# A change to a kernel

A Trainium2 kernel in raw Bass. Each change is traced through the code before it is run; then its result is given, and at the end why.

## The inputs

From the reference program:

~~~python
kernel_name = 'mk_seq_preln_d1_jaxref_r4_629980'
_drawn_inputs = setup_inputs
def setup_inputs(seed: int=0):
    np.random.seed(seed)
    _w = jnp.asarray
    def _L0_attn_setup():
        import jax, jax.numpy as jnp
        import numpy as np
        HID = 512
        HEADS = 16
        HD = HID // HEADS
        EPS = 1e-06
        def _heads(x, b, s):
            return x.reshape(b, s, HEADS, HD).transpose(0, 2, 1, 3)
        key = jax.random.key(seed)
        ks = jax.random.split(key, 9)
        s = 1.0 / np.sqrt(HID)
        return {'hidden_states': jax.random.normal(ks[0], (4, 1024, HID), jnp.float32), 'q_w': jax.random.normal(ks[1], (HID, HID), jnp.float32) * s, 'q_b': jnp.zeros((HID,), jnp.float32), 'k_w': jax.random.normal(ks[2], (HID, HID), jnp.float32) * s, 'k_b': jnp.zeros((HID,), jnp.float32), 'v_w': jax.random.normal(ks[3], (HID, HID), jnp.float32) * s, 'v_b': jnp.zeros((HID,), jnp.float32), 'o_w': jax.random.normal(ks[4], (HID, HID), jnp.float32) * s, 'o_b': jnp.zeros((HID,), jnp.float32)}
    _L0_attn_in = _L0_attn_setup()
    def _L0_ffn_setup():
        import math
        import jax, jax.numpy as jnp
        import numpy as np
        NUM_EXPERTS = 8
        TOP_K = 2
        CAP_FACTOR = 1.25
        D_MODEL = 512
        D_HIDDEN = 2048
        B, S = (4, 512)
        key = jax.random.key(seed)
        ks = jax.random.split(key, 6)
        x = jax.random.normal(ks[0], (B, S, D_MODEL), dtype=jnp.float32)
        gating_w = jax.random.normal(ks[1], (D_MODEL, NUM_EXPERTS), dtype=jnp.float32) * (1.0 / math.sqrt(D_MODEL))
        w1 = jax.random.normal(ks[2], (NUM_EXPERTS, D_MODEL, D_HIDDEN), dtype=jnp.float32) * (1.0 / math.sqrt(D_MODEL))
        b1 = jnp.zeros((NUM_EXPERTS, D_HIDDEN), dtype=jnp.float32)
        w2 = jax.random.normal(ks[3], (NUM_EXPERTS, D_HIDDEN, D_MODEL), dtype=jnp.float32) * (1.0 / math.sqrt(D_HIDDEN))
        b2 = jnp.zeros((NUM_EXPERTS, D_MODEL), dtype=jnp.float32)
        return {'x': x, 'gating_w': gating_w, 'w1': w1, 'b1': b1, 'w2': w2, 'b2': b2}
    _L0_ffn_in = _L0_ffn_setup()
    _d = {'L0_attn_hidden_states': _L0_attn_in['hidden_states'], 'L0_attn_q_w': _L0_attn_in['q_w'], 'L0_attn_q_b': _L0_attn_in['q_b'], 'L0_attn_k_w': _L0_attn_in['k_w'], 'L0_attn_k_b': _L0_attn_in['k_b'], 'L0_attn_v_w': _L0_attn_in['v_w'], 'L0_attn_v_b': _L0_attn_in['v_b'], 'L0_attn_o_w': _L0_attn_in['o_w'], 'L0_attn_o_b': _L0_attn_in['o_b'], 'L0_ffn_gating_w': _L0_ffn_in['gating_w'], 'L0_ffn_w1': _L0_ffn_in['w1'], 'L0_ffn_b1': _L0_ffn_in['b1'], 'L0_ffn_w2': _L0_ffn_in['w2'], 'L0_ffn_b2': _L0_ffn_in['b2']}
    _x0 = _d['L0_attn_hidden_states']
    _d['L0_attn_hidden_states'] = jax.random.normal(jax.random.fold_in(jax.random.key(seed), 1), (4, 1024, 512), dtype=_x0.dtype)
    del _x0
    return _d
def setup_inputs(seed=0):
    import zlib
    import numpy as np
    out = dict(_drawn_inputs(seed))
    spreads = {'L0_attn_q_b': (0.0, 0.685),
     'L0_attn_k_b': (0.0, 0.8),
     'L0_attn_v_b': (0.0, 0.1),
     'L0_attn_o_b': (0.0, 0.1),
     'L0_ffn_b1': (0.0, 0.1),
     'L0_ffn_b2': (0.0, 0.1)}
    factors = {'L0_attn_q_w': 3.376}
    for name, (base, spread) in spreads.items():
        noise = np.random.default_rng([zlib.crc32(name.encode()), seed]).standard_normal(out[name].shape)
        drawn = base * np.exp(spread * noise) if base else spread * noise
        out[name] = jnp.asarray(drawn.astype(out[name].dtype))
    for name, factor in factors.items():
        out[name] = (out[name] * factor).astype(out[name].dtype)
    return out
~~~

## The kernel

This version passes the check below. Parts that the changes do not touch are left out, as marked.

~~~python
from contextlib import ExitStack
import concourse.bass as bass
from concourse import mybir
F32 = mybir.dt.float32
F32R = mybir.dt.float32r
I32 = mybir.dt.int32
ALU = mybir.AluOpType
ACT = mybir.ActivationFunctionType
AX = mybir.AxisListType
P = 128
HEAD_DIM = 32
LN_EPS = 1e-5
# ... lines 13 to 17 left out
def moe_block(nc, x_in, wq_t, bq, wk_t, bk, wv_t, bv, wo_t, bo, gate_w, w1, b1, w2, b2, out):
    B, S, D = x_in.shape
    E, _, HID = w1.shape
    T = B * S
    NT = S // P
    KC = D // P
    G = KC
# ... lines 25 to 44 left out
    with ctx:
        def sb(name, shape, dt=F32, scope=ctx):
            return scope.enter_context(nc.sbuf_tensor(name, shape, dt))
        def sem(name):
            return ctx.enter_context(nc.semaphore(name))
        bank = [ctx.enter_context(nc.psum_tensor(f"bank{i}", [P, 512], F32)) for i in range(8)]
        stage = sb("stage", [P, 2, 2048])
# ... lines 52 to 57 left out
        whi, wlo = {}, {}
        for c in "kvq":
            whi[c], wlo[c] = sa(f"w{c}_hi", [P, KC, D], F32R), sa(f"w{c}_lo", [P, KC, D], F32R)
        xt_hi = sa("xt_hi", [P, KC, S], F32R)
        xt_lo = sa("xt_lo", [P, KC, S], F32R)
        whi["o"], wlo["o"] = sa("wo_hi", [P, KC, D], F32R), sa("wo_lo", [P, KC, D], F32R)
        xb = sa("xb", [P, NT, D])
        qp = sa("qp", [P, KC, S])
        xn = sa("xn", [P, 2, D])
# ... lines 67 to 70 left out
        qt = sa("qt", [P, 512])
        qe = sa("qe", [P, 512])
# ... lines 73 to 75 left out
        bqt = sa("bqt", [P, KC])
        kvd = sa("kvd", [P, G, P + HPG])
        at = sa("at", [P, 2, D])
        at_hi = sa("at_hi", [P, 2, KC, P], F32R)
        at_lo = sa("at_lo", [P, 2, KC, P], F32R)
        x1 = sa("x1", [P, 2, D])
        x1n = sa("x1n", [P, 2, D])
        nt = sa("nt", [P, KC, P])
        gw = sa("gw", [P, KC, E])
# ... lines 85 to 118 left out
        st_landed = [n_(f"st_landed{i}") for i in range(2)]
        small_landed = n_("small_landed")
# ... lines 121 to 124 left out
        st_hi, st_lo = n_("st_hi"), n_("st_lo")
        stats_done, mv_done, ve_done, rstd_done = n_("stats_done"), n_("mv_done"), n_("ve_done"), n_("rstd_done")
        xn_done, bo_added = n_("xn_done"), n_("bo_added")
        xt_full, xt_hi_done, xt_lo_done = n_("xt_full"), n_("xt_hi_done"), n_("xt_lo_done")
# ... lines 129 to 133 left out
        q_full, qt_done, qm_done, qe_done, qp_done = n_("q_full"), n_("qt_done"), n_("qm_done"), n_("qe_done"), n_("qp_done")
# ... lines 135 to 137 left out
        stats2_done, mv2_done, ve2_done, rstd2_done, x1n_done = n_("stats2_done"), n_("mv2_done"), n_("ve2_done"), n_("rstd2_done"), n_("x1n_done")
        x1n_stored = [n_(f"x1n_stored{i}") for i in range(2)]
        nt_full, nt_done = n_("nt_full"), n_("nt_done")
        lg_full = n_("lg_full")
        route = n_("route")
        lg_exp_in, lg_exp = n_("lg_exp_in"), n_("lg_exp")
        cnt_done, cum_full = n_("cnt_done"), n_("cum_full")
        cum_read, rec_done = n_("cum_read"), n_("rec_done")
        ids_done = n_("ids_done")
        scattered = [n_(f"scattered{i}") for i in range(4)]
        recs_free = n_("recs_free")
        phase_a = n_("phase_a")
        pb = ExitStack()
        LEAD = 4
        STEPS = LEAD + NT + 6
        W1_STEPS = [j if j < RING else j + 1 for j in range(PAIRS)]
        W = P + HPG
# ... lines 155 to 160 stand in the diff
        planned, plan_ready = n_("planned"), n_("plan_ready")
        def carry(eng):
            eng.sem_inc(carrier, 1)
        def tiles_of(eng, e):
            e_ = slice(e, e + 1) if isinstance(e, int) else bass.ds(e, 1)
            return (eng.value_load(plan[0:1, EXTRA, e_], min_val=0, max_val=TPE - 1),
                    eng.value_load(plan[0:1, BEFORE, e_], min_val=0, max_val=E * TPE))
        def staged(eng, n):
            eng.wait_ge(st_landed[n % 2], 16 * (n // 2 + 1))
        def alloc_b():
            names = {}
            b = lambda name, shape, dt=F32: names.__setitem__(name, sb(name, shape, dt, pb))
            b("w1_hi", [P, KC, HID], F32R)
            b("w1_lo", [P, KC, HID], F32R)
# ... lines 175 to 178 left out
            b("et_hi", [P, KC, TT], F32R)
            b("et_lo", [P, KC, TT], F32R)
# ... lines 181 to 194 left out
        stage1 = stage[:].rearrange("p a (b c) -> p (a b) c", c=1024)
# ... lines 196 to 211 left out
        ctx.enter_context(pb)
        h_bank = bank[0:4]
        et_bank = bank[4:6]
        y_bank = bank[6:8]
        LAG = 2
        block = ctx.enter_context(nc.Block())
        @block.sync
        def _(sp):
            def load_x(b, i):
                sp.dma_start(xb[:, i, :], xrows[b, i] if isinstance(b, int) else
                             xrows[bass.ds(b, 1), i].rearrange("a p d -> (a p) d")).then_inc(x_landed[i], 16)
# ... lines 223 to 245 stand in the diff
                sp.dma_start(out[T + r * P:T + (r + 1) * P, :], zrow[:]).then_inc(zrow_stored, 16)
            sp.dma_start(table.rearrange("(p s) c -> p s c", p=P), tabinit[:]).then_inc(tab_stored, 16)
            def load_w1(e, j):
                sp.wait_ge(w1_ready, PAIRS * e + j + 1)
                w1v = w1[e] if isinstance(e, int) else w1[bass.ds(e, 1)].rearrange("a d h -> (a d) h")
                sp.dma_start(stage1[:, j % RING, :].rearrange("p (c h) -> p c h", c=KC),
                             w1v[:, 256 * j:256 * (j + 1)].rearrange("(c p) h -> p c h", p=P)) \
                    .then_inc(w1_landed[j % RING], 16)
            def load_w2(e, j):
                sp.wait_ge(w2_ready, PAIRS * e + j + 1)
                w2v = w2[e] if isinstance(e, int) else w2[bass.ds(e, 1)].rearrange("a h d -> (a h) d")
# ... lines 257 to 259 left out
            def batch(b, last):
                for i in range(NT):
# ... lines 262 to 274 left out
                    sp.wait_ge(x1n_done, v + 1)
                    sp.dma_start(normed_t[bass.ds(b, 1), i].rearrange("a p d -> (a p) d"), x1n[:, i % 2, :]) \
                        .then_inc(x1n_stored[i % 2], 16)
            sp.wait_ge(st_lo, 4)
# ... lines 279 to 298 left out
            def tile_loads(g, n, following):
                sp.wait_ge(adds_done, g + 1)
                load_tab_s(n)
                if following is not None:
# ... lines 303 to 330 left out
        def _(pool):
# ... lines 332 to 335 left out
            nc.gpsimd.iota(tabinit_i[:], [[1, SLOTS // P]], base=0, channel_multiplier=SLOTS // P).then_inc(ids_done, 1)
            nc.gpsimd.iota(tok_id[:], [[P, T // P]], base=0, channel_multiplier=1).then_inc(ids_done, 1)
            nc.gpsimd.iota(ei[:], [[1, E]], base=0, channel_multiplier=0).then_inc(ids_done, 1)
            pool.wait_ge(const_set, 4)
            nc.gpsimd.affine_select(out=ident[:], in_=ident[:], compare_op=ALU.not_equal, fill=1.0, base=0,
                                    pattern=[[-1, P]], channel_multiplier=1).then_inc(const_done, 1)
            nc.gpsimd.affine_select(out=headmask[:], in_=headmask[:], compare_op=ALU.is_ge, fill=0.0, base=0,
                                    pattern=[[-HEAD_DIM, HPG], [0, HEAD_DIM]], channel_multiplier=1).then_inc(mask_cut, 1)
            nc.gpsimd.affine_select(out=upper[:], in_=upper[:], compare_op=ALU.is_ge, fill=0.0, base=-1,
                                    pattern=[[1, P]], channel_multiplier=-1).then_inc(const_done, 1)
            pool.wait_ge(mask_cut, 1)
            nc.gpsimd.affine_select(out=headmask[:], in_=headmask[:], compare_op=ALU.is_ge, fill=0.0,
                                    base=HEAD_DIM - 1, pattern=[[HEAD_DIM, HPG], [0, HEAD_DIM]],
                                    channel_multiplier=-1).then_inc(const_done, 1)
            pool.wait_ge(small_landed, 80)
            def norm_scale(v, done, var, tmp_, out_, step_done, ready):
                pool.wait_ge(done, v + 1)
                carry(pool)
                nc.gpsimd.tensor_scalar(tmp_, var, LN_EPS, None, ALU.add).then_inc(step_done, 1)
                pool.wait_ge(step_done, v + 1)
                nc.gpsimd.tensor_tensor(out_, tmp_, nhalf[:], ALU.pow).then_inc(ready, 1)
            def steps(a, n, first=0):
                for s in range(first, STEPS):
                    i = s - LEAD
                    if due(a, i):
                        norm_scale(NT * a + i, mv_done, mv[:, i % 2, 1:2], ve[:, i % 2:i % 2 + 1],
                                   rstd[:, i % 2:i % 2 + 1], ve_done, rstd_done)
                    i = s - LEAD - 1
                    if due(a, i):
                        pool.wait_ge(xn_done, NT * a + i + 1)
                        nc.gpsimd.tensor_tensor(xb[:, i, :], xb[:, i, :], bob[:], ALU.add).then_inc(bo_added, 1)
                    i = s - 2
                    if due(n, i):
                        norm_scale(NT * n + i, mv2_done, mv2[:, 1:2], ve2[:], rstd2[:], ve2_done, rstd2_done)
                if n is not None:
                    scatter(n)
            def scatter(b):
                for c in range(TOP_K):
                    pool.wait_ge(rec_done, TOP_K * b + c + 1)
                    carry(pool)
                    for i in range(NT):
                        nc.gpsimd.indirect_dma_start(
                            out=table, out_offset=bass.IndirectOffsetOnAxis(ap=slot_i[:, c, i:i + 1], axis=0),
                            in_=rec[:, c, i, :], in_offset=None, bounds_check=SLOTS - 1, oob_is_err=False,
                        ).then_inc(scattered[(NT * c + i) % 4], 16)
                for q in range(4):
                    pool.wait_ge(scattered[q], 16 * (TOP_K * NT // 4) * (b + 1))
                pool.sem_inc(recs_free, 1)
            pool.sem_inc(recs_free, 1)
            pool.wait_ge(tab_stored, 16)
            steps(0, None, LEAD)
            with pool.Fori(0, B - 1) as b:
                steps(b + 1, b)
            steps(None, B - 1)
            pool.wait_ge(zrow_stored, 64)
            for i in range(2):
                pool.wait_ge(x1n_stored[i], 16 * (T // P // 2 + 1))
                pool.wait_ge(x1_stored[i], 16 * (T // P // 2 + 1))
            pool.drain().then_inc(phase_a, 1)
            def gather(g):
                pool.wait_ge(tabg_landed, 16 * (g + 1))
                pool.wait_ge(et_full, HT * g + 1)
                carry(pool)
                for h in range(HT):
                    nc.gpsimd.indirect_dma_start(
                        out=xg[:, h, :], out_offset=None, in_=normed,
# ... lines 402 to 417 left out
            def expert(e, more):
                extra, before = tiles_of(pool, e)
                with pool.Fori(0, TPE - 1) as t:
                    with pool.If(t < extra):
                        gather(before + t + 1)
                        add_rows(before + t)
                if more:
                    gather(before + extra + 1)
                add_rows(before + extra)
            with pool.Fori(0, E - 1) as e:
                expert(e, True)
# ... lines 429 to 437 stand in the diff
            act.sem_inc(h32_done, 4)
            def split_hi(src, dst, done):
                nc.scalar.activation(dst, src[:].rearrange("p (c t) -> p c t", c=KC), ACT.Copy).then_inc(done, 1)
            def w1_split(e, j):
                act.wait_ge(w1_landed[j % RING], e * (16 * PAIRS // RING) + 16 * (j // RING + 1))
                nc.scalar.activation(w1_hi[:, :, 256 * j:256 * (j + 1)],
                                     stage1[:, j % RING, :].rearrange("p (c h) -> p c h", c=KC), ACT.Copy) \
# ... lines 445 to 450 stand in the diff
                        act.wait_ge(q_full, v + 1)
                        act.wait_ge(qp_done, v + 1)
                        nc.scalar.activation(qt[:], bank[1][:], ACT.Identity, bias=bqt[:, c % KC:c % KC + 1]) \
# ... lines 454 to 466 stand in the diff
                        if i >= 2:
                            act.wait_ge(o_full, v - 1)
                        act.wait_ge(att_full, v + 1)
                        split_hi(bank[7], at_hi[:, i % 2], att_hi_done)
                    i = s - LEAD - 3
# ... lines 472 to 482 stand in the diff
                        if s == 0:
                            act.wait_ge(q_full, N_ATT)
                        w1_split(0, W1_STEPS.index(s))
            steps(0, None, LEAD)
            with act.Fori(0, B - 1) as b:
                steps(b + 1, b)
            steps(None, B - 1)
            act.drain().then_inc(phase_a, 1)
            def w2_split(e, j):
                act.wait_ge(w2_landed[j % RING], e * (16 * PAIRS // RING) + 16 * (j // RING + 1))
                nc.scalar.activation(w2_hi[:, 2 * j:2 * j + 2, :],
                                     stage2[:, j % RING, :].rearrange("p (c d) -> p c d", c=2), ACT.Copy) \
# ... lines 495 to 497 left out
            def rows_hi(g):
                if not (isinstance(g, int) and g == 0):
                    act.wait_ge(h_full, MC * g)
                for c in range(2):
                    act.wait_ge(et_full, 2 * g + c + 2)
                    nc.scalar.activation(et_hi[:, 2 * c:2 * c + 2, :], et_bank[c][:].rearrange("p (c t) -> p c t", c=2),
                                         ACT.Copy).then_inc(et_split_hi, 1)
            def y_weight(g):
                act.wait_ge(tabs_landed, 16 * (g + 1))
                for h in range(HT):
                    act.wait_ge(y_read, HT * g + h + 2)
                    nc.scalar.activation(ys[:, h, :], ys[:, h, :], ACT.Copy, scale=tab_s[:, h, 1:2]) \
# ... lines 510 to 531 left out
            def b1_load(e, before):
# ... lines 533 to 535 left out
                nc.scalar.activation(b1_cur[:], src, ACT.Copy).then_inc(b1_copied, 1)
# ... lines 537 to 554 left out
        def _(dve):
            ve_ = nc.vector
            dve.sem_inc(qp_done, 1)
            dve.sem_inc(xt_lo_done, 1)
# ... lines 559 to 567 left out
            dve.sem_inc(y_read, 1)
            ve_.memset(ones[:], 1.0)
            ve_.memset(zrow[:], 0.0).then_inc(dconst_done, 1)
            ve_.memset(tabinit[:], 0.0).then_inc(tab_zeroed, 1)
            ve_.memset(vx[:, :, :, P:P + 1], 1.0)
            ve_.memset(base[:, NT, :], 0.0).then_inc(base_zeroed, 1)
            dve.wait_ge(base_zeroed, 1)
            dve.wait_ge(ids_done, 3)
            dve.wait_ge(tab_zeroed, 1)
            ve_.tensor_scalar(tabinit[:, :, 0].bitcast(I32), tabinit_i[:], PAD - 1, T, ALU.bitwise_and, ALU.bitwise_or) \
                .then_inc(dconst_done, 1)
            ve_.tensor_copy(ef[:], ei[:]).then_inc(ids_done, 1)
# ... lines 580 to 591 stand in the diff
            def w1_lo_part(e, j):
                dve.wait_ge(w1_split_hi, PAIRS * e + j + 1)
                ve_.tensor_tensor(w1_lo[:, :, 256 * j:256 * (j + 1)],
                                  stage1[:, j % RING, :].rearrange("p (c h) -> p c h", c=KC),
                                  w1_hi[:, :, 256 * j:256 * (j + 1)].bitcast(F32), ALU.subtract).then_inc(w1_ready, 1)
            def steps(a, n, first=0):
                for s in range(first, STEPS):
                    if a is not None and s == LEAD + NT + 4:
                        dve.wait_ge(kv_acc, NT * (a + 1) + 2)
                        hm = headmask[:].rearrange("p h c -> p (h c)")
                        for r in range(2):
                            acc = bank[3 + r][:, 0:2 * (P + 1)].rearrange("p (g c) -> p g c", g=2)
# ... lines 604 to 609 left out
                    i = s - LEAD
                    if due(a, i):
                        v = NT * a + i
                        dve.wait_ge(x_landed[i], 16 * (a + 1))
                        if i >= 2:
                            dve.wait_ge(xn_done, v - 1)
                        ve_.bn_stats(stats[:, i % 2, :], xb[:, i, :]).then_inc(stats_done, 1)
                        dve.wait_ge(stats_done, v + 1)
                        carry(dve)
                        ve_.bn_aggr(mv[:, i % 2, :], stats[:, i % 2, :]).then_inc(mv_done, 1)
                    i = s - 3
                    if due(n, i):
                        v = NT * n + i
                        dve.wait_ge(rstd2_done, v + 1)
                        dve.wait_ge(x1n_stored[i % 2], 16 * (NT // 2 * n + i // 2 + 1))
                        if i >= 2:
# ... lines 626 to 637 stand in the diff
                        dve.wait_ge(o_full, v + 1)
                        if i > 0:
                            dve.wait_ge(x1n_done, v)
                        dve.wait_ge(bo_added, v + 1)
                        dve.wait_ge(x1_stored[i % 2], 16 * (NT // 2 * n + i // 2 + 1))
                        ve_.tensor_tensor(x1[:, i % 2, :], bank[7][:], xb[:, i, :], ALU.add).then_inc(x1_done, 1)
                        dve.wait_ge(x1_done, v + 1)
                        ve_.bn_stats(stats2[:], x1[:, i % 2, :]).then_inc(stats2_done, 1)
# ... lines 646 to 651 stand in the diff
                        dve.wait_ge(qe_done, v + 1)
                        ve_.scalar_tensor_tensor(out=qp[:, c % KC, 512 * (c // KC):512 * (c // KC + 1)], in0=qt[:],
                                                 scalar=0.0, in1=qe[:], op0=ALU.max, op1=ALU.add).then_inc(qp_done, 1)
                    i = s - LEAD - 3
                    if due(a, i):
                        v = NT * a + i
                        dve.wait_ge(v_full, v + 1)
                        dve.wait_ge(kv_acc, v + 1)
                        ve_.tensor_tensor(vx[:, i % 2, :, 0:P], bank[2][:].rearrange("p (g c) -> p g c", g=G),
                                          bvb[:].rearrange("p (g c) -> p g c", g=G), ALU.add).then_inc(v_done, 1)
                    i = s - LEAD - 3
                    if due(a, i):
# ... lines 664 to 666 left out
                        ve_.tensor_tensor(kt[:], bank[1][:], bkb[:], ALU.add).then_inc(kt_done, 1)
# ... lines 668 to 670 left out
                    if due(n, i):
                        dve.wait_ge(att_hi_done, NT * n + i + 1)
                        split_lo(bank[7], at_lo[:, i % 2], at_hi[:, i % 2], att_lo_done)
                    i = s - LEAD - 3
                    if due(a, i):
# ... lines 676 to 680 left out
                    if due(n, i):
# ... lines 682 to 684 left out
                        sides = ((bank[6][:, 0:(G - 1) * W], slice(0, G - 1)), (bank[5][:, Z0:Z0 + W], slice(G - 1, G)))
# ... lines 686 to 694 left out
                        for src, gs in sides:
                            ng = gs.stop - gs.start
                            ins = ve_.tensor_tensor(
                                at[:, i % 2, P * gs.start:P * gs.stop].rearrange("p (g h c) -> p g h c", h=HPG, c=HEAD_DIM),
                                src.rearrange("p (g c) -> p g c", c=W)[:, :, 0:P].rearrange("p g (h c) -> p g h c", h=HPG),
                                zi[:, 1, gs, :].unsqueeze(3).to_broadcast([P, ng, HPG, HEAD_DIM]), ALU.mult)
                        ins.then_inc(at_done, 1)
                    i = s - LEAD - 1
                    if due(a, i):
                        v = NT * a + i
                        dve.wait_ge(rstd_done, v + 1)
                        if i >= 2:
# ... lines 707 to 726 stand in the diff
            def stepper(b, part):
                k = [ROUTE_STEPS * b + sum(PARTS[:part]), 0]
                def step(ins):
                    k[1] += 1
                    ins.then_inc(route, 1)
                    dve.wait_ge(route, k[0] + k[1])
                return step, k
            def col(c):
                return m[:, c, :]
            def wide(ap):
                return ap.unsqueeze(2).to_broadcast([P, NT, E])
            efw = ef[:].unsqueeze(1).to_broadcast([P, NT, E])
            def route_logits(b):
                step, k = stepper(b, 0)
                dve.wait_ge(lg_full, NT * (b + 1) + 1)
                step(ve_.tensor_copy(lg[:], bank[5][:, 0:R].rearrange("p (t e) -> p t e", e=E)))
                step(ve_.tensor_reduce(col(RM), lg[:], AX.X, ALU.max))
                ve_.tensor_tensor(gt[:], lg[:], wide(col(RM)), ALU.subtract).then_inc(lg_exp_in, 1)
                assert k[1] == PARTS[0]
# ... lines 746 to 750 left out
            def route_gates(b):
                step, k = stepper(b, 1)
                dve.wait_ge(lg_exp, b + 1)
                step(ve_.tensor_reduce(col(RS), gt[:], AX.X, ALU.add))
                step(ve_.reciprocal(col(WS), col(RS)))
                step(ve_.tensor_tensor(gt[:], gt[:], wide(col(WS)), ALU.mult))
                choose(step, 0)
                assert k[1] == PARTS[1]
            def route_choices(b):
                step, k = stepper(b, 2)
                step(ve_.tensor_reduce(col(I1), tmp[:], AX.X, ALU.min))
                step(ve_.tensor_tensor(oh[:, 0], efw, wide(col(I1)), ALU.is_equal))
                step(ve_.scalar_tensor_tensor(out=gt[:], in0=oh[:, 0], scalar=-2.0, in1=gt[:], op0=ALU.mult,
                                              op1=ALU.add))
                choose(step, 1)
                step(ve_.tensor_reduce(col(I1), tmp[:], AX.X, ALU.min))
                step(ve_.tensor_tensor(oh[:, 1], efw, wide(col(I1)), ALU.is_equal))
                ve_.tensor_tensor(cnt[:], oh[:, 0], oh[:, 1], ALU.add).then_inc(cnt_done, 1)
                assert k[1] == PARTS[2]
            def route_positions(b):
# ... lines 771 to 773 left out
                ve_.tensor_copy(cums[:].rearrange("p a r -> p (a r)"), bank[5][:, R:3 * R]).then_inc(cum_read, 1)
# ... lines 775 to 782 left out
            def route_records(b, c):
                step, k = stepper(b, 4 + c)
                if c == 0:
                    dve.wait_ge(recs_free, b + 1)
                    step(ve_.reciprocal(col(WS), col(WS)))
                step(ve_.tensor_tensor(tmp[:], pos[:], oh[:, c], ALU.mult))
                step(ve_.tensor_reduce(col(SL), tmp[:], AX.X, ALU.add))
                step(ve_.tensor_scalar(col(VA), col(SL), float(CAP), float(SLOTS), ALU.is_ge, ALU.mult))
                step(ve_.tensor_tensor(col(SL), col(SL), col(VA), ALU.add))
                step(ve_.tensor_tensor(tmp[:], oh[:, c], ecap[:].unsqueeze(1).to_broadcast([P, NT, E]), ALU.mult))
                step(ve_.tensor_reduce(col(VA), tmp[:], AX.X, ALU.add))
                step(ve_.tensor_tensor(slot_i[:, c, :], col(SL), col(VA), ALU.add))
                step(ve_.tensor_tensor(rec[:, c, :, 1], col(G1 + c), col(WS), ALU.mult))
                ids = tok_id[:, bass.ds(b * NT, NT)]
                carry(dve)
                ve_.tensor_copy(rec[:, c, :, 0].bitcast(I32), ids).then_inc(rec_done, 1)
                assert k[1] == PARTS[4 + c], k[1]
            steps(0, None, LEAD)
            with dve.Fori(0, B - 1) as b:
                steps(b + 1, b)
            steps(None, B - 1)
# ... lines 804 to 819 left out
            def w2_lo_part(e, j):
                dve.wait_ge(w2_split_hi, PAIRS * e + j + 1)
                ve_.tensor_tensor(w2_lo[:, 2 * j:2 * j + 2, :],
                                  stage2[:, j % RING, :].rearrange("p (c d) -> p c d", c=2),
                                  w2_hi[:, 2 * j:2 * j + 2, :].bitcast(F32), ALU.subtract).then_inc(w2_ready, 1)
            def rows_lo(g):
                for c in range(2):
                    dve.wait_ge(et_split_hi, 2 * g + c + 1)
                    ve_.tensor_tensor(et_lo[:, 2 * c:2 * c + 2, :], et_bank[c][:].rearrange("p (c t) -> p c t", c=2),
                                      et_hi[:, 2 * c:2 * c + 2, :].bitcast(F32), ALU.subtract).then_inc(et_ready, 1)
# ... lines 830 to 835 left out
            def tile(e, g, final, more):
                for mm in range(MC):
# ... lines 838 to 842 left out
                    ve_.tensor_tensor(h_lo[:, mm % 4, :], h32[:, mm % 2, :], h_hi[:, mm % 4, :].bitcast(F32),
                                      ALU.subtract).then_inc(h_ready, 1)
# ... lines 845 to 870 left out
        def _(pe):
            mm_ = nc.tensor.matmul
            pe.sem_inc(kv_acc, 2)
            pe.sem_inc(lg_full, 1)
# ... lines 875 to 885 left out
                return ins
            def turn(dst, src):
                for c in range(KC):
                    ins = nc.tensor.transpose(dst[:, P * c:P * (c + 1)], src[:, P * c:P * (c + 1)], ident[:])
                return ins
            def steps(a, n, first=0):
                for s in range(first, STEPS):
                    i = s - 2
                    if due(n, i):
                        v = NT * n + i
                        pe.wait_ge(st_lo, 4)
# ... lines 897 to 903 stand in the diff
                        for k in range(KC):
# ... lines 905 to 919 stand in the diff
                        o, h = c % KC, c // KC
                        pe.wait_ge(st_lo, 3)
                        pe.wait_ge(xt_lo_done, NT * a + 4 * h + 5)
                        pe.wait_ge(qt_done, v + 1)
                        pe.wait_ge(kt_done, NT * a + min(c + 2, NT - 1) + 2)
                        product(bank[1][:], lambda k: (whi["q"][:, k, P * o:P * (o + 1)], wlo["q"][:, k, P * o:P * (o + 1)]),
                                lambda k: (xt_hi[:, k, 512 * h:512 * (h + 1)], xt_lo[:, k, 512 * h:512 * (h + 1)]),
                                KC).then_inc(q_full, 1)
                    i = s - LEAD - 3
# ... lines 929 to 941 stand in the diff
                        product(bank[1][:], toks, lambda k: (whi["k"][:, k, :], wlo["k"][:, k, :]), KC).then_inc(k_full, 1)
                    i = s - 1
                    if due(n, i):
                        v = NT * n + i
                        pe.wait_ge(at_done, v + 2)
                        if i > 0:
                            pe.wait_ge(x1_done, v)
                        turn(bank[7], at[:, i % 2, :]).then_inc(att_full, 1)
                    i = s - LEAD - 4
                    if due(a, i):
                        v = NT * a + i
                        pe.wait_ge(kp_done, v + 2)
                        pe.wait_ge(v_done, v + 2)
                        for g in range(G):
                            dst = bank[3 + g // 2][:, (P + 1) * (g % 2):(P + 1) * (g % 2 + 1)]
                            ins = mm_(dst, kp[:, i % 2, P * g:P * (g + 1)], vx[:, i % 2, g, :],
                                      start=(i == 0 and g % 2 == 0), stop=(i == NT - 1), skip_group_check=True)
                        ins.then_inc(kv_acc, 1)
                    i = s
                    if due(n, i):
                        v = NT * n + i
                        pe.wait_ge(kvd_done, 2 * (n + 1))
                        pe.wait_ge(qp_done, QC * n + KC * (i // 4 + 1) + 1)
                        pe.wait_ge(at_done, v + 1)
                        if i == 0:
                            pe.wait_ge(cum_read, n + 1)
                        for g in range(G):
                            q_ = qp[:, g, P * i:P * (i + 1)]
# ... lines 970 to 984 stand in the diff
                        mm_(bank[5][:, 2 * R:3 * R], ones[:], c2, start=True, stop=True).then_inc(cum_full, 1)
            steps(0, None, LEAD)
            with pe.Fori(0, B - 1) as b:
                steps(b + 1, b)
            steps(None, B - 1)
            pe.drain().then_inc(phase_a, 1)
            def rows(g):
                for h in range(HT):
                    pe.wait_ge(gathered[h], 16 * (g + 1))
                if not (isinstance(g, int) and g == 0):
                    pe.wait_ge(et_ready, 2 * g)
# ... lines 996 to 1001 left out
            def tile(e, g, more):
                for mm in range(MC + LAG):
                    if mm < MC:
# ... lines 1005 to 1010 left out
                        product(h_bank[mm % 4][:, 0:TT], lambda k: (w1_hi[:, k, cols], w1_lo[:, k, cols]),
                                lambda k: (et_hi[:, k, :], et_lo[:, k, :]), KC).then_inc(h_full, 1)
# ... lines 1013 to 1060 left out
~~~

## The check

Each version is built for the chip and then run in the instruction-level simulator with its race detector on. The run must end, and the outputs must be finite and agree with the reference within bounds. A version can fail by a data race, a semaphore race, a deadlock, NaN or inf, wrong values, a read of memory that it has not written, or a refusal by the build. The simulator fills memory that was never written with NaN and refuses most reads of bytes that still belong to an earlier tile. The race detector takes semaphore waits and drains, with what follows from them, as order. Queue order serves between TensorE's matmuls and transposes, except in the row-tile case below; on another engine it does not order a compute instruction's write after an earlier compute instruction's read, whatever the distance. It also counts as data races, when nothing orders them, two engines on one PSUM bank and 32-partition quadrant, reads included; two matmuls from different row tiles of one tiling mode into one bank and quadrant; and two Pool instructions in which different Q7 cores both read or both write the same 16 partitions, the cores being counted from each operand's start partition. A wait on an engine's compute instruction covers its earlier compute instructions. Most reads of SBUF or PSUM bytes last written under another tensor's name are refused, padding included.

## Change 1, to the kernel above

~~~diff
--- before.py
+++ after.py
@@ -155,6 +155,8 @@
         Z0 = 3 * R
         QC = HB * KC
         N_ATT = B * QC
+        MATRICES = "vkqo"
+        MATRIX_STEPS = (LEAD + 2, LEAD + 2, LEAD + 5, LEAD + 7)
         def due(batch_, i, count=NT):
             return batch_ is not None and 0 <= i < count
         carrier = n_("carrier")
@@ -223,23 +225,27 @@
             for i in range(2):
                 sp.sem_inc(x1_stored[i], 16)
                 sp.sem_inc(x1n_stored[i], 16)
-            for i in range(2):
-                load_x(0, i)
-            for n, w in enumerate((wk_t, wv_t)):
-                sp.dma_start(stage[:, n, :].rearrange("p (c d) -> p c d", c=KC),
-                             w.rearrange("(c p) d -> p c d", p=P)).then_inc(st_landed[n], 16)
+            def load_matrix(m, w):
+                if m >= 2:
+                    sp.wait_ge(st_lo, m - 1)
+                sp.dma_start(stage[:, m % 2, :].rearrange("p (c d) -> p c d", c=KC),
+                             w.rearrange("(c p) d -> p c d", p=P)).then_inc(st_landed[m % 2], 16)
+            load_x(0, 0)
+            load_matrix(0, wv_t)
+            load_x(0, 1)
+            load_matrix(1, wk_t)
             sp.dma_start(bkb[:], bk.partition_broadcast(P)).then_inc(small_landed, 16)
             sp.dma_start(bvb[:], bv.partition_broadcast(P)).then_inc(small_landed, 16)
             sp.dma_start(bob[:], bo.partition_broadcast(P)).then_inc(small_landed, 16)
             sp.dma_start(gw[:], gate_w.rearrange("(c p) e -> p c e", p=P)).then_inc(small_landed, 16)
             with nc.allow_non_contiguous_dma(reason="512 biases"):
                 sp.dma_start(bqt[:], bq.rearrange("(c p) -> p c", p=P)).then_inc(small_landed, 16)
-            for i in range(2, NT):
+            load_x(0, 2)
+            load_x(0, 3)
+            load_matrix(2, wq_t)
+            for i in range(4, NT):
                 load_x(0, i)
-            for n, w in ((2, wq_t), (3, wo_t)):
-                sp.wait_ge(st_lo, n - 1)
-                sp.dma_start(stage[:, n % 2, :].rearrange("p (c d) -> p c d", c=KC),
-                             w.rearrange("(c p) d -> p c d", p=P)).then_inc(st_landed[n % 2], 16)
+            load_matrix(3, wo_t)
             sp.wait_ge(dconst_done, 2)
             for r in range(PAD // P):
                 sp.dma_start(normed[T + r * P:T + (r + 1) * P, :], zrow[:]).then_inc(zrow_stored, 16)
@@ -429,9 +435,9 @@
             expert(E - 1, False)
         @block.scalar
         def _(act):
-            for n, c in enumerate("kvqo"):
-                staged(act, n)
-                nc.scalar.activation(whi[c][:], stage[:, n % 2, :].rearrange("p (c d) -> p c d", c=KC),
+            def matrix_hi(m):
+                staged(act, m)
+                nc.scalar.activation(whi[MATRICES[m]][:], stage[:, m % 2, :].rearrange("p (c d) -> p c d", c=KC),
                                      ACT.Copy).then_inc(st_hi, 1)
             act.wait_ge(small_landed, 80)
             act.sem_inc(qt_done, 1)
@@ -445,6 +451,13 @@
                     .then_inc(w1_split_hi, 1)
             def steps(a, n, first=0):
                 for s in range(first, STEPS):
+                    i = s - LEAD - 2
+                    if due(a, i):
+                        act.wait_ge(xt_full, NT * a + i + 1)
+                        split_hi(bank[0], xt_hi[:, :, P * i:P * (i + 1)], xt_hi_done)
+                    for m_ in range(KC):
+                        if n is None and s == MATRIX_STEPS[m_]:
+                            matrix_hi(m_)
                     c = s - LEAD - 6
                     if due(a, c, QC):
                         v = QC * a + c
@@ -454,13 +467,6 @@
                             .then_inc(qt_done, 1)
                         act.wait_ge(qm_done, v + 1)
                         nc.scalar.activation(qe[:], qe[:], ACT.Exp).then_inc(qe_done, 1)
-                    i = s - 4
-                    if due(n, i):
-                        v = NT * n + i
-                        act.wait_ge(nt_full, v + 1)
-                        act.wait_ge(lg_full, v + 1)
-                        nc.scalar.activation(nt[:], bank[0][:].rearrange("p (c t) -> p c t", c=KC), ACT.Copy) \
-                            .then_inc(nt_done, 1)
                     i = s - 1
                     if due(n, i):
                         v = NT * n + i
@@ -472,11 +478,14 @@
                     if due(a, i):
                         act.wait_ge(km_done, NT * a + i + 1)
                         nc.scalar.activation(ke[:], ke[:], ACT.Exp).then_inc(ke_done, 1)
-                    i = s - LEAD - 2
-                    if due(a, i):
-                        act.wait_ge(xt_full, NT * a + i + 1)
-                        split_hi(bank[0], xt_hi[:, :, P * i:P * (i + 1)], xt_hi_done)
-                    if n is not None and s == NT + 5:
+                    i = s - 3
+                    if due(n, i):
+                        v = NT * n + i
+                        act.wait_ge(nt_full, v + 1)
+                        act.wait_ge(lg_full, v + 1)
+                        nc.scalar.activation(nt[:], bank[0][:].rearrange("p (c t) -> p c t", c=KC), ACT.Copy) \
+                            .then_inc(nt_done, 1)
+                    if n is not None and s == NT + 4:
                         act.wait_ge(lg_exp_in, n + 1)
                         nc.scalar.activation(gt[:], gt[:], ACT.Exp).then_inc(lg_exp, 1)
                     if a is None and s in W1_STEPS:
@@ -580,12 +589,12 @@
             dve.wait_ge(ids_done, 4)
             ve_.tensor_scalar(ecap[:], ef[:], float(CAP), None, ALU.mult).then_inc(ids_done, 1)
             dve.wait_ge(ids_done, 5)
-            for n, c in enumerate("kvqo"):
-                dve.wait_ge(st_hi, n + 1)
-                ve_.tensor_tensor(wlo[c][:], stage[:, n % 2, :].rearrange("p (c d) -> p c d", c=KC),
-                                  whi[c][:].bitcast(F32), ALU.subtract).then_inc(st_lo, 1)
             dve.wait_ge(small_landed, 80)
             dve.wait_ge(const_done, 3)
+            def matrix_lo(m):
+                dve.wait_ge(st_hi, m + 1)
+                ve_.tensor_tensor(wlo[MATRICES[m]][:], stage[:, m % 2, :].rearrange("p (c d) -> p c d", c=KC),
+                                  whi[MATRICES[m]][:].bitcast(F32), ALU.subtract).then_inc(st_lo, 1)
             def split_lo(src, dst, hi, done):
                 ve_.tensor_tensor(dst, src[:].rearrange("p (c t) -> p c t", c=KC), hi.bitcast(F32),
                                   ALU.subtract).then_inc(done, 1)
@@ -626,12 +635,6 @@
                             dve.wait_ge(nt_full, v - 1)
                         ve_.tensor_scalar(x1n[:, i % 2, :], x1[:, i % 2, :], mv2[:, 0:1], rstd2[:], ALU.subtract,
                                           ALU.mult).then_inc(x1n_done, 1)
-                    c = s - LEAD - 6
-                    if due(a, c, QC):
-                        v = QC * a + c
-                        dve.wait_ge(qt_done, v + 2)
-                        dve.wait_ge(qp_done, v + 1)
-                        ve_.tensor_scalar(qe[:], qt[:], 0.0, None, ALU.min).then_inc(qm_done, 1)
                     i = s - 2
                     if due(n, i):
                         v = NT * n + i
@@ -646,6 +649,19 @@
                         dve.wait_ge(stats2_done, v + 1)
                         carry(dve)
                         ve_.bn_aggr(mv2[:], stats2[:]).then_inc(mv2_done, 1)
+                    i = s - LEAD - 2
+                    if due(a, i):
+                        dve.wait_ge(xt_hi_done, NT * a + i + 1)
+                        split_lo(bank[0], xt_lo[:, :, P * i:P * (i + 1)], xt_hi[:, :, P * i:P * (i + 1)], xt_lo_done)
+                    for m_ in range(KC):
+                        if n is None and s == MATRIX_STEPS[m_]:
+                            matrix_lo(m_)
+                    c = s - LEAD - 6
+                    if due(a, c, QC):
+                        v = QC * a + c
+                        dve.wait_ge(qt_done, v + 2)
+                        dve.wait_ge(qp_done, v + 1)
+                        ve_.tensor_scalar(qe[:], qt[:], 0.0, None, ALU.min).then_inc(qm_done, 1)
                     c = s - LEAD - 6
                     if due(a, c, QC):
                         v = QC * a + c
@@ -707,20 +723,16 @@
                             dve.wait_ge(xt_full, v - 1)
                         ve_.tensor_scalar(xn[:, i % 2, :], xb[:, i, :], mv[:, i % 2, 0:1], rstd[:, i % 2:i % 2 + 1],
                                           ALU.subtract, ALU.mult).then_inc(xn_done, 1)
-                    i = s - LEAD - 2
-                    if due(a, i):
-                        dve.wait_ge(xt_hi_done, NT * a + i + 1)
-                        split_lo(bank[0], xt_lo[:, :, P * i:P * (i + 1)], xt_hi[:, :, P * i:P * (i + 1)], xt_lo_done)
+                    if n is not None and s == NT + 3:
+                        route_logits(n)
                     if n is not None and s == NT + 4:
-                        route_logits(n)
+                        route_gates(n)
                     if n is not None and s == NT + 5:
-                        route_gates(n)
+                        route_choices(n)
                     if n is not None and s == NT + 6:
-                        route_choices(n)
-                    if n is not None and s == NT + 7:
                         route_positions(n)
-                    if n is not None and s in (NT + 8, NT + 9):
-                        route_records(n, s - NT - 8)
+                    if n is not None and s in (NT + 7, NT + 8):
+                        route_records(n, s - NT - 7)
                     if a is None and s in W1_STEPS:
                         w1_lo_part(0, W1_STEPS.index(s))
             PARTS = (2, 6, 8, NT + 4, 9, 8)
@@ -897,7 +909,7 @@
                         pe.wait_ge(att_lo_done, v + 1)
                         product(bank[7][:], lambda k: (at_hi[:, i % 2, k, :], at_lo[:, i % 2, k, :]),
                                 lambda k: (whi["o"][:, k, :], wlo["o"][:, k, :]), KC).then_inc(o_full, 1)
-                    i = s - 5
+                    i = s - 4
                     if due(n, i):
                         pe.wait_ge(nt_done, NT * n + i + 1)
                         pe.wait_ge(at_done, NT * n + min(s, NT) + 1)
@@ -905,15 +917,14 @@
                             ins = mm_(bank[5][:, E * i:E * (i + 1)], nt[:, k, :], gw[:, k, :], start=(k == 0),
                                       stop=(k == KC - 1))
                         ins.then_inc(lg_full, 1)
-                    i = s - 4
-                    if due(n, i):
-                        v = NT * n + i
-                        pe.wait_ge(x1n_done, v + 1)
-                        if i > 0:
-                            pe.wait_ge(nt_done, v)
-                        if due(a, s - LEAD - 3):
-                            pe.wait_ge(xt_lo_done, NT * a + s - LEAD - 3 + 2)
-                        turn(bank[0], x1n[:, i % 2, :]).then_inc(nt_full, 1)
+                    i = s - LEAD - 2
+                    if due(a, i):
+                        v = NT * a + i
+                        pe.wait_ge(xn_done, v + 1)
+                        pe.wait_ge(xt_lo_done, v + 1)
+                        if due(n, s - 4):
+                            pe.wait_ge(nt_done, NT * n + s - 4 + 1)
+                        turn(bank[0], xn[:, i % 2, :]).then_inc(xt_full, 1)
                     c = s - LEAD - 6
                     if due(a, c, QC):
                         v = QC * a + c
@@ -929,13 +940,14 @@
                     toks = lambda k: (xt_hi[:, k, P * i:P * (i + 1)], xt_lo[:, k, P * i:P * (i + 1)])
                     if due(a, i):
                         v = NT * a + i
-                        pe.wait_ge(st_lo, 2)
+                        pe.wait_ge(st_lo, 1)
                         pe.wait_ge(xt_lo_done, v + 2)
                         pe.wait_ge(v_done, v + 1)
                         product(bank[2][:], toks, lambda k: (whi["v"][:, k, :], wlo["v"][:, k, :]), KC).then_inc(v_full, 1)
                     i = s - LEAD - 3
                     if due(a, i):
                         v = NT * a + i
+                        pe.wait_ge(st_lo, 2)
                         pe.wait_ge(kt_done, v + 1)
                         if i >= 3:
                             pe.wait_ge(qt_done, QC * a + i - 3 + 2)
@@ -970,15 +982,16 @@
                             dst = bank[6][:, W * g:W * (g + 1)] if g < G - 1 else bank[5][:, Z0:Z0 + W]
                             ins = mm_(dst, q_, kvd[:, g, :], start=True, stop=True)
                         ins.then_inc(num_full, 1)
-                    i = s - LEAD - 2
-                    if due(a, i):
-                        v = NT * a + i
-                        pe.wait_ge(xn_done, v + 1)
-                        pe.wait_ge(xt_lo_done, v + 1)
-                        if due(n, s - 4):
-                            pe.wait_ge(nt_done, NT * n + s - 4 + 1)
-                        turn(bank[0], xn[:, i % 2, :]).then_inc(xt_full, 1)
-                    if n is not None and s == NT + 7:
+                    i = s - 3
+                    if due(n, i):
+                        v = NT * n + i
+                        pe.wait_ge(x1n_done, v + 1)
+                        if i > 0:
+                            pe.wait_ge(nt_done, v)
+                        if due(a, s - LEAD - 2):
+                            pe.wait_ge(xt_lo_done, NT * a + s - LEAD - 2 + 2)
+                        turn(bank[0], x1n[:, i % 2, :]).then_inc(nt_full, 1)
+                    if n is not None and s == NT + 6:
                         pe.wait_ge(cnt_done, n + 1)
                         c2 = cnt[:].rearrange("p t e -> p (t e)")
                         mm_(bank[5][:, R:2 * R], upper[:], c2, start=True, stop=True)
~~~

### Trace

1. Hunks in the order of the diff.
- Names: `MATRICES = "vkqo"`, `MATRIX_STEPS` = (6, 6, 9, 11) with `LEAD = 4`.
- SP: start-up loads reordered through `load_matrix`; `stage`, `st_landed`, waits on `st_lo`.
- ACT: the four-matrix loop before `steps` becomes `matrix_hi`; `whi`, `st_hi`.
- ACT steps: the xt split and matrices come first, the `nt` copy moves to `s - 3`, the Exp of `gt` to NT+4; bank 0.
- DVE: the matrix loop becomes `matrix_lo`; `wlo`, `st_lo`.
- DVE steps: the `qe` min moves down, the xt lo split moves up, and routing runs one step earlier.
- PE: logits at `s - 4`, the xn transpose earlier, the x1n transpose at `s - 3`, V waits `st_lo` 1, K waits `st_lo` 2, counts at NT+6.

2. Sizes: S = 1024, NT = 8, KC = 4, B = 4, STEPS = 4 + 8 + 6 = 18. Steps of the first call run s = 4..17 with a = 0 and n = None. `n is None` holds only in that call, so each matrix is split once, in the order v, k, q, o.

3. Does the order v, k, q, o agree with the waits? V needs the first matrix (`st_lo` 1), K the second (2), q the third (`pe.wait_ge(st_lo, 3)`), o the fourth (4). SP loads `wv_t`, `wk_t`, `wq_t`, `wo_t` into slots 0, 1, 0, 1. The counts match.

4. Is stage slot 0 overwritten too early? `load_matrix(2)` waits `st_lo` 1. That increment comes from the lo subtraction, which itself waited on `st_hi` 1, so both readers of slot 0 are done. `load_matrix(3)` waits `st_lo` 2 for slot 1 likewise. Each DMA is followed by the full 16 on its own semaphore before the read: `staged(act, m)` waits 16, 16, 32, 32. No race here.

5. Next, who must run before `st_lo` reaches 1? Formerly the DVE did its matrices ahead of `steps`, needing only ACT and the loads. Now `matrix_lo(0)` sits in step s = 6 of the DVE's stream. Walking the DVE by hand:
- s = 4: `bn_stats` and `bn_aggr` of tile 0 (`x_landed[0]`), giving `mv_done` 1.
- s = 5: statistics of tile 1, then at `i = s - LEAD - 1` = 0 `dve.wait_ge(rstd_done, v + 1)`, meaning `rstd_done` >= 1, then xn 0.
- s = 6: statistics of tile 2, `xt_hi_done` >= 1, the lo split, and then `matrix_lo(0)`.
So `st_lo` 1 needs `rstd_done` 1, and also xn 0, its PE transpose and ACT's hi split.

6. Who gives `rstd_done` 1? Pool's `norm_scale(0, ...)` in its `steps(0, None, LEAD)` at s = 4: `nc.gpsimd.tensor_tensor(out_, tmp_, nhalf[:], ALU.pow).then_inc(ready, 1)`. What stands in front of that call on Pool is:
`pool.sem_inc(recs_free, 1)`
`pool.wait_ge(tab_stored, 16)`
`steps(0, None, LEAD)`
Pool therefore computes no rstd until the table initialisation is stored.

7. Who gives `tab_stored` 16? SP, with `sp.dma_start(table.rearrange(...), tabinit[:]).then_inc(tab_stored, 16)`. In SP's program this stands after `load_matrix(0)`, `load_matrix(1)`, the biases, x 2 and 3, `load_matrix(2, wq_t)`, x 4..7, `load_matrix(3, wo_t)`, `sp.wait_ge(dconst_done, 2)` and the zero rows. `load_matrix(2)` begins with `sp.wait_ge(st_lo, 1)`, and the wait is met by SP itself before it issues anything later; the Trainium skill on DMA says that a semaphore wait sits on the issuing sequencer before dispatch.

8. The loop is then closed:
- SP at `st_lo` >= 1 waits for DVE step 6.
- DVE in step 5 waits for `rstd_done` >= 1 from Pool.
- Pool waits for `tab_stored` >= 16 from SP, behind SP's wait.
None of the three can move. ACT waits meanwhile at s = 6 on `xt_full` 1, and PE on `xn_done` 1.

9. Could a starting credit break the loop? On `rstd_done`: the wait is `v + 1` and the producer adds one per tile, so a credit of one would let xn 0 run before rstd 0; a correct kernel cannot hold one. On `tab_stored`: the wait is exactly one DMA's 16, and SP's printed preamble credits only `x1_stored` and `x1n_stored`. On `st_lo`: final waits of 4 equal the four matrices. Some DVE credit lines (559 to 567) are left out, but a credit there would defeat the same waits in the passing version.

10. Did the earlier version have this loop? It too had SP waiting on `st_lo` 1 and 2 before the table store, but there the DVE's matrix loop ran before `steps` and needed neither `rstd_done` nor `tab_stored`. Its start-up waits `ids_done`, `tab_zeroed`, `base_zeroed` come from Pool's iotas, which run before the `tab_stored` wait, and DVE memsets. So the move itself makes the cycle.

11. Would the race detector meet something earlier? Up to the stall the traffic is loads into distinct buffers, constants, and tile 0 and 1 statistics. `const_done` 3 and `small_landed` 80 are reachable: SP issues the five small loads before the blocked wait. `dconst_done` is added by the DVE before `steps`. Nothing there touches PSUM on two engines.

12. Remaining places, briefly. Bank 0 alternates: the xn transpose at step s waits `nt_done` NT·n + s − 3, covering x1n tile s − 4; the x1n transpose at `s - 3` waits `xt_lo_done` NT·a + s − 5, which with the one credit covers tile s − 6 of the same step. ACT and DVE orders match it. Logits of tile 7 issue at s = 11, and `route_logits` waits `lg_full` 8(b+1)+1; the Exp at s = 12 follows `lg_exp_in` of s = 11. The counts at s = 14 follow `cnt_done` of s = 13. These hold.

13. Weighing: the three-way wait of step 8 is certain on every schedule, lies in fixed program order on three engines, and comes before any output exists. The forecast is a deadlock during start-up, with SP at `st_lo` 1, DVE at `rstd_done` 1 and Pool at `tab_stored` 16.

Verdict before the run: it deadlocks (chance of passing: 3 in 100).

### Result

The version deadlocked.

~~~text
DeadlockException: Deadlock detected!
simulate(): machine quiescent with 17 timeline(s) still parked — deadlock:
  core 0 I-1171: parked on SemWait { wait: SyncWait { sync_type: semaphore, id: 127, ant_name: Some("xt_full"), wait_mode: sem_ge_imm, wait_value: Some(1), wait_reg: None }, receive_overhead_ns: 8 }
  core 0 I-2120: parked on SemWait { wait: SyncWait { sync_type: semaphore, id: 124, ant_name: Some("rstd_done"), wait_mode: sem_ge_imm, wait_value: Some(1), wait_reg: None }, receive_overhead_ns: 7 }
  core 0 I-4146: parked on SemWait { wait: SyncWait { sync_type: semaphore, id: 125, ant_name: Some("xn_done"), wait_mode: sem_ge_imm, wait_value: Some(1), wait_reg: None }, receive_overhead_ns: 12 }
[cut]
~~~

## Trying a fix

Steps 5 to 8 found it: the message parks DVE on rstd_done 1, PE on xn_done 1 and ACT on xt_full 1; SP and Pool fall in the cut. Only `scatter` needs the stored table, so Pool's tab_stored wait belongs after its first `steps` call.

~~~diff
--- before.py
+++ after.py
@@ -389,6 +389,6 @@
                 pool.sem_inc(recs_free, 1)
             pool.sem_inc(recs_free, 1)
+            steps(0, None, LEAD)
             pool.wait_ge(tab_stored, 16)
-            steps(0, None, LEAD)
             with pool.Fori(0, B - 1) as b:
                 steps(b + 1, b)
~~~

Pool's first `steps` call has n = None and never scatters, so it can supply rstd_done while SP waits on st_lo. x 0 to 2 are issued before that wait, so DVE reaches step 6 and frees SP. The wait still precedes every scatter. The risk is a race that the stall hid, in the moved bank 0 or bank 5 work or in an order through tab_stored resting on left-out lines; the printed waits look sufficient. Chance of passing: 88 in 100.

The patched version passed the check.

The run confirms the reordering in the simulator; the patched version was not run on a chip. It cures the fault, adds no wait and gives up no part of the change. Another place would be SP: its table store, with `dconst_done` 2, ahead of `load_matrix(2, wq_t)`. "Only `scatter` needs the stored table" holds inside Pool's `steps`; SP's later `load_tab_s(n)` likely reads the table too.

## Why change 1 failed

The rule is in the code: a cycle of waits in program order stops every engine on it, whatever the timing. Before the change, Pool's wait also stood ahead of its first `steps` call and SP's waits on `st_lo` also stood ahead of the table store, but the DVE's matrix loop ran ahead of its step loop and needed no rstd. The Trainium skill on debugging hangs names unsatisfiable semaphore waits as a cause of hangs, so a chip would hang too (not run).

The trace in hindsight. The forecast of a deadlock was right, and steps 5 to 8 decided it. The patched version passes with the moved bank 0 and routing work in place, which agrees with the conclusions of step 12.

Step 12 is false in "waits `xt_lo_done` NT·a + s − 5": the code has `NT * a + s - LEAD - 2 + 2`, which is NT·a + s − 4. Less the one credit, that is s − 5 tiles, the last being tile s − 6, so its conclusion stands.

Step 9 argued past left-out lines about credits. The message settles `rstd_done`, which had not reached 1. The row for `tab_stored` is cut, but a deadlock fits no credit there.

To carry over. When start-up work is moved from ahead of an engine's step loop into that loop, list the waits it now stands behind and follow each through the other engines' program order, to see whether one needs an instruction queued behind a wait on the moved work.
